# A change to a kernel

A Trainium2 kernel in raw Bass. Each change is traced through the code before it is run; then its result is given, and at the end why.

## The inputs

From the reference program:

~~~python
kernel_name = 'mk_seq_postln_d1_jaxref_r4_e1f632'
~~~

The reference program's inputs, by name, type and shape:

~~~text
L0_attn_X: float32 [8, 1024, 256]
L0_attn_W_Q: float32 [256, 256]
L0_attn_W_K: float32 [256, 256]
L0_attn_W_V: float32 [256, 256]
L0_ffn_w_gate: float32 [704, 256]
L0_ffn_w_up: float32 [704, 256]
L0_ffn_w_down: float32 [256, 704]
~~~

## The kernel

This version passes the check below. Parts that the changes do not touch are left out, as marked.

~~~python
from contextlib import ExitStack
import concourse.bass as bass
from concourse import mybir
F32 = mybir.dt.float32
F32R = mybir.dt.float32r
I32 = mybir.dt.int32
ALU = mybir.AluOpType
ACT = mybir.ActivationFunctionType
AX_X = mybir.AxisListType.X
NB = 8
L = 1024
D = 256
F = 704
P = 128
QB = 16
NT = L // P
TILES = NB * NT
DH = D // P
CW = 512
FC = 6
FP = FC * P
FH = F // 2
LAST = F - (FC - 1) * P
GAMMA = 0.9
EPS = 1e-5
DTW = 2 * L - P
MAGIC = 2.0 ** 22
SUBNORMAL = 1.5
FLOOR = SUBNORMAL * MAGIC
NO_SIGN = 0x7FFFFFFF
TIES_DOWN = 1.0 + 2.0 ** -22
MIN_SCALE = 1e-12
X_STEP = {1: 0, 5: 1}
K_STEP = {2: 0, 6: 1}
V_STEP = {3: 0, 7: 1}
Q_STEP = {4: 0, 0: 1}
LAG = 5
class Batch:
    def __init__(self, b, reg=None):
        self.b, self.reg = b, reg
    def lin(self, k, c):
        return k * self.b + c if self.reg is None else self.reg * k + (k + c)
    def odd(self, plus=0):
        return (self.b + plus) % 2 if self.reg is None else (self.reg + (1 + plus)) % 2
    def has_next(self):
        return self.reg is not None or 0 <= self.b < NB - 1
class Tile:
    def __init__(self, batch, j, lag):
        self.batch, self.off, self.lag = batch, j - lag, lag
        self.slot = (j - lag) % NT
    def n(self, k=1, c=0):
        return self.batch.lin(NT * k, k * self.off + c)
    def ok(self):
        return self.batch.reg is not None or 0 <= NT * self.batch.b + self.off < TILES
def wait(eng, sem, value):
    if not isinstance(value, int) or value > 0:
        eng.wait_ge(sem, value)
def build(nc, x, xt, wq, wk, wv, wg, wu, wd, decay, rope, ident_in, out):
# ... lines 59 to 61 left out
    with ExitStack() as ctx:
        def sb(name, shape, dt=F32):
            return ctx.enter_context(nc.sbuf_tensor(name, shape, dt))
        def ps(name, shape):
            return ctx.enter_context(nc.psum_tensor(name, shape, F32))
        def sem(name):
            return ctx.enter_context(nc.semaphore(name))
# ... lines 69 to 80 left out
        xt_h = sb("xt_h", [P, DH, CW], F32R)
        xt_l = sb("xt_l", [P, DH, CW], F32R)
# ... lines 83 to 91 left out
        xin = sb("xin", [P, DH, CW])
        xres = sb("xres", [P, D])
        prob = sb("prob", [P, L])
# ... lines 95 to 123 left out
        ps_o = ps("ps_o", [P, CW])
        ps_y = ps("ps_y", [P, CW])
# ... lines 126 to 149 left out
        xth_done = sem("xth_done")
# ... lines 151 to 161 left out
        r1_done = sem("r1_done")
# ... lines 163 to 178 left out
        hinv_done = sem("hinv_done")
# ... lines 180 to 192 left out
        xtl_done = sem("xtl_done")
# ... lines 194 to 196 left out
        wtl_done = sem("wtl_done")
# ... lines 198 to 209 left out
        wn_done = sem("wn_done")
        block = ctx.enter_context(nc.Block())
        def run_batches(eng, step, after_step=None):
            for j in range(NT):
                step(Batch(0), j)
                if after_step is not None:
                    after_step(j)
            with eng.Fori(0, NB - 2) as i:
                for j in range(NT):
                    step(Batch(None, i), j)
            for j in range(NT + LAG):
                step(Batch(NB - 1), j)
        def rotation(batch, j):
            if j in K_STEP and batch.has_next():
                return 1, K_STEP[j], 1, 2 * K_STEP[j]
            if j == 0:
                return 0, 1, 0, 3
            if j in Q_STEP and batch.has_next() and j > 0:
                return 0, 0, 1, 1
            return None
        def values_chunk(batch, j):
            return V_STEP.get(j) if batch.has_next() else None
        def projecting(batch, j):
            return rotation(batch, j) is not None or values_chunk(batch, j) is not None
        WR = FC + 2
        WG = FC + 3
        x1_flat = x1[:].rearrange("p a n -> p (a n)")
        th_flat = th[:].rearrange("p a n -> p (a n)")
        w_buffers = [decay_t[:, 0:2 * D], decay_t[:, 2 * D:4 * D], x1_flat[:, 0:2 * D], h[:, 0, 0:F], h[:, 1, 0:F],
                     x1_flat[:, 2 * D:4 * D], h[:, 0, 0:F], h[:, 1, 0:F]]
        rot_buffers = (rot_a[:], rot_b[:])
        rot_borrowed = (prob[:].rearrange("p (a n) -> p a n", a=2), h[:, :, 0:CW])
        w_load_after = {FC: 4, FC + 1: 5}
        w_magnitudes = [he[:], th_flat]
        w_scales = [hsc[:]] + [t[:, 0:3 * (F // QB)].rearrange("p (a n) -> p a n", a=3) for t in (r2, yout)]
        def w_rows(n):
            return LAST if n == FC - 1 else P
        def w_values(n):
            return w_buffers[n][0:w_rows(n), 0:2 * D if n < FC else F]
        def w_magnitude(n):
            return w_magnitudes[n % 2][0:w_rows(n), 0:2 * D if n < FC else F]
        def w_scale(n):
            return w_scales[n % 3][0:w_rows(n), :, 0:(2 * D if n < FC else F) // QB]
        def w_bank(g):
            return (ps_o if g < 5 and g % 2 == 0 else ps_y)[:].rearrange("p (a n) -> p a n", a=4)
        def w_bank_free(g):
            return g if g > 5 else g - 1
        @block.sync
        def _(sp):
            def load_chunk(batch, q):
                if batch.reg is None:
                    src = x_chunks[batch.lin(2, q)]
                else:
                    src = x_chunks[bass.ds(batch.lin(2, q), 1)].rearrange("o p a n -> (o p) a n")
                sp.dma_start(xin[:], src).then_inc(xin_in, 16)
            def tile_of(dram, tile):
                if tile.batch.reg is None:
                    return dram[tile.n()]
                return dram[bass.ds(tile.n(), 1)].rearrange("o p d -> (o p) d")
            def load_weights(n):
                if n in w_load_after:
                    sp.wait_ge(wt_done, w_load_after[n])
                if n < FC:
                    for g, w in enumerate((wg, wu)):
                        sp.dma_start(w_values(n)[:, g * D:(g + 1) * D], w[n * P:n * P + w_rows(n), :])\
                            .then_inc(w_arrived[n], 16)
                else:
                    a = n - FC
                    sp.dma_start(w_values(n), wd[a * P:(a + 1) * P, :]).then_inc(w_arrived[n], 16)
            sp.dma_start(ident[:], ident_in).then_inc(ident_arrived, 16)
            load_chunk(Batch(0), 0)
            sp.dma_start(rope_t[:], rope[0]).then_inc(rope_in, 16)
            load_weights(0)
            load_weights(1)
            sp.wait_ge(xtl_done, 1)
            load_chunk(Batch(0), 1)
            load_weights(2)
# ... lines 287 to 294 left out
            def step(batch, j):
                t = Tile(batch, j, 0)
                if t.ok():
                    wait(sp, r1_done, t.n())
                    sp.dma_start(xres[:], tile_of(x_tiles, t)).then_inc(xres_in, 16)
                if j in (0, 2) and batch.has_next():
                    wait(sp, xtl_done, batch.lin(2, 2 + j // 2))
                    load_chunk(batch, 2 + j // 2)
                if j == 1 and batch.has_next():
                    wait(sp, rotmul_done, batch.lin(8, 8))
                    sp.dma_start(rope_t[:], rope[0]).then_inc(rope_in, 16)
                if j == 5 and batch.has_next():
                    wait(sp, rotmul_done, batch.lin(8, 8 + 4))
                    sp.dma_start(rope_t[:], rope[1]).then_inc(rope_in, 16)
                t = Tile(batch, j, LAG)
                if t.ok():
                    wait(sp, y2_done, t.n(1, 1))
                    sp.dma_start(tile_of(out_tiles, t), yout[:]).then_inc(out_stored, 16)
            def after_step(j):
                if j == 0:
                    for n in range(FC, WR):
                        load_weights(n)
# ... lines 317 to 319 left out
        def _(pe):
            def product(dst, terms, last_inc, start=True, stop=True):
                n = len(terms)
                for i, (a_h, a_l, b_h, b_l) in enumerate(terms):
                    pe.matmul(dst, a_h, b_h, start=(start and i == 0), stop=False)
                    pe.matmul(dst, a_h, b_l, start=False, stop=False)
                    mm = pe.matmul(dst, a_l, b_h, start=False, stop=(stop and i == n - 1))
                if last_inc is not None:
                    mm.then_inc(last_inc, 1)
            def transposes(dst, sources, done):
                for i, src in enumerate(sources):
                    r = src.shape[0]
                    mm = pe.transpose(dst[:, i, 0:r], src, ident[0:r, 0:r])
                mm.then_inc(done, 1)
            def project(which, done):
                for m in range(2):
                    cols = slice(which * D + m * P, which * D + (m + 1) * P)
                    product(ps_g[:, m, :],
                            [(wqkv_h[:, a, cols], wqkv_l[:, a, cols], xt_h[:, a, :], xt_l[:, a, :])
                             for a in range(DH)], done if m == 1 else None)
            def values(bank):
                for n in range(4):
                    rows = slice(n * P, (n + 1) * P)
                    product(bank[:, n // 2, (n % 2) * D:(n % 2 + 1) * D],
                            [(xt_h[:, a, rows], xt_l[:, a, rows], wqkv_h[:, a, 2 * D:], wqkv_l[:, a, 2 * D:])
                             for a in range(DH)], v_done if n == 3 else None)
            def weight_transposes(g):
                if g < FC:
                    pe.wait_ge(wquant_done, g + 1)
                    sources = [w_values(g)[:, m * P:(m + 1) * P] for m in range(4)]
                else:
                    pe.wait_ge(wquant_done, WR)
                    sources = [h[:, a, c * P:(c + 1) * P] for c in (2 * (g - FC), 2 * (g - FC) + 1) for a in range(2)]
                if w_bank_free(g) > 0:
                    pe.wait_ge(wtl_done, w_bank_free(g))
                transposes(w_bank(g), sources, wt_done)
            pe.wait_ge(wqkvl_done, 1)
            pe.wait_ge(xtl_done, 1)
            project(1, k_done)
            pe.wait_ge(wqkvl_done, 3)
            values(ps_s)
            pe.wait_ge(rotmul_done, 2)
            project(0, q_done)
            pe.wait_ge(xtl_done, 2)
            pe.wait_ge(vl_done, 1)
            values(ps_s)
            pe.wait_ge(rotmul_done, 4)
            project(1, k_done)
            pe.wait_ge(ident_arrived, 16)
            for g in range(3):
                weight_transposes(g)
            def scores(batch, j, kc):
                def key(t, a, kc):
                    return t[:, bass.ds(batch.odd() * (DH * L) + (a * L + kc * CW), CW)]
                cols = slice((j % 4) * P, (j % 4 + 1) * P)
                product(ps_s[:, kc, :],
                        [(q_h[:, j // 4, a, cols], q_l[:, j // 4, a, cols], key(k_h, a, kc), key(k_l, a, kc))
                         for a in range(DH)], s_done if kc == 1 else None)
            def gate_up(r):
                for g in range(2):
                    cols = slice(r * FH, (r + 1) * FH)
                    product(ps_g[:, g, 0:FH],
                            [(xqt_h[:, a, :], xqt_l[:, a, :], wgu_h[:, a, g, cols], wgu_l[:, a, g, cols])
                             for a in range(DH)], gu_done if g == 1 else None)
            def step(batch, j):
                now, prev, gu, dn, fin = (Tile(batch, j, lag) for lag in range(5))
                if prev.ok():
                    wait(pe, decayed, prev.n(1, 1))
                    for g in range(2):
                        wait(pe, htl_done, fin.n(2, g + 1))
                        transposes(ps_t[:, g], [prob[:, n * P:(n + 1) * P] for n in range(4 * g, 4 * g + 4)], pt_done)
                rot, c_v = rotation(batch, j), values_chunk(batch, j)
                if now.ok():
# ... lines 393 to 403 left out
                if rot is not None:
                    which, c, on, _ = rot
                    wait(pe, xtl_done, batch.lin(2, 2 * on + c + 1))
                    project(which, k_done if which else q_done)
                if c_v is not None:
                    wait(pe, xtl_done, batch.lin(2, 2 + c_v + 1))
                    values(ps_g)
                if now.ok():
                    scores(batch, j, 1)
                if gu.ok():
                    wait(pe, xq_done, gu.n(1, 1))
                    wait(pe, r2_done, fin.n())
                    if isinstance(gu.n(), int) and gu.n() == 0:
                        pe.wait_ge(wtl_done, WG)
                    transposes(ps_xqt, [xv[:, a * P:(a + 1) * P] for a in range(DH)], xqt_done)
                if prev.ok():
                    vb = -1 if j == 0 else 0
                    wait(pe, ptl_done, prev.n(2, 1))
                    wait(pe, vl_done, batch.lin(2, 2 * vb + 2))
                    wait(pe, r1_done, prev.n())
                    if isinstance(prev.n(), int) and prev.n() == 0:
                        pe.wait_ge(wtl_done, 5)
                    def val(t, n):
                        return t[:, bass.ds(batch.odd(vb) * (NT * D) + n * D, D)]
                    def over_keys(tiles):
                        return [(pt_h[:, n, :], pt_l[:, n, :], val(v_h, n), val(v_l, n)) for n in tiles]
                    product(ps_o[:, 0:D], over_keys(range(NT // 2)), None, stop=False)
                    wait(pe, ptl_done, prev.n(2, 2))
                    product(ps_o[:, 0:D], over_keys(range(NT // 2, NT)), o_done, start=False)
                if gu.ok():
                    wait(pe, xqtl_done, gu.n(1, 1))
                    wait(pe, h_done, gu.n(2, 0))
                    if rot is not None:
                        wait(pe, rotmul_done, batch.lin(8, 8 * rot[2] + 2 * rot[3] + 2))
# ... lines 438 to 440 left out
                if fin.ok():
                    wait(pe, htl_done, fin.n(2, 2))
                    wait(pe, r2_done, fin.n())
                    if gu.ok():
                        wait(pe, xqtl_done, gu.n(1, 1))
                    product(ps_y[:, 0:D], [(ht_h[:, n, :], ht_l[:, n, :], wd_h[:, n, :], wd_l[:, n, :])
                                           for n in range(FC)], y_done)
                if dn.ok():
                    wait(pe, hq_done, dn.n(1, 1))
                    if prev.ok():
                        wait(pe, ptl_done, prev.n(2, 2))
                    transposes(ps_t[:, 0], [h[:, dn.slot % 2, n * P:(n + 1) * P] for n in range(4)], ht_done)
                    transposes(ps_t[:, 1], [h[:, dn.slot % 2, n * P:(n + 1) * P] for n in range(4, FC)], ht_done)
                if gu.ok():
                    wait(pe, h_done, gu.n(2, 1))
                    gate_up(1)
            def after_step(j):
                for g in {0: (3, 4), 1: range(5, WG)}.get(j, ()):
                    weight_transposes(g)
            run_batches(pe, step, after_step)
        @block.scalar
        def _(act):
            def xt_high():
                nc.scalar.copy(xt_h[:], xin[:]).then_inc(xth_done, 1)
            def v_high(odd, c):
                nc.scalar.copy(v_h[:, bass.ds(odd * (NT * D) + c * 4 * D, 4 * D)],
                               ps_g[:].rearrange("p a n -> p (a n)")).then_inc(vh_done, 1)
            def rotated_high(which, odd, c, src=rot_buffers[0]):
                if which:
                    for a in range(DH):
                        ins = nc.scalar.copy(k_h[:, bass.ds(odd * (DH * L) + (a * L + c * CW), CW)],
                                             src[:, a, :])
                else:
                    ins = nc.scalar.copy(q_h[:, c], src)
                ins.then_inc(kqh_done, 1)
            def weight_magnitude(n):
                act.wait_ge(wn_done, n + 1)
                if n >= 2:
                    act.wait_ge(wgrid_done, n - 1)
                nc.scalar.activation(w_magnitude(n), w_values(n), ACT.Abs, scale=MAGIC).then_inc(wabs_done, 1)
            def weight_high(g):
                act.wait_ge(wt_done, g + 1)
                if g < FC:
                    r = w_rows(g)
                    dst = wgu_h[:, :, :, g * P:g * P + r].rearrange("p a g n -> p g a n")
                    src = w_bank(g).rearrange("p (g a) n -> p g a n", g=2)[:, :, :, 0:r]
                else:
                    m = g - FC
                    dst = wd_h[:, 2 * m:2 * m + 2, :].rearrange("p c (a n) -> p c a n", a=2)
                    src = w_bank(g).rearrange("p (c a) n -> p c a n", c=2)
                nc.scalar.copy(dst, src).then_inc(wth_done, 1)
            def first_rotated(n, which, c, src=rot_buffers[0]):
                act.wait_ge(rot_done, 2 * n)
                rotated_high(which, 0, c, src)
            for n, (w, dst) in enumerate(((wk, prob[:, 0:2 * D]), (wq, prob[:, 2 * D:4 * D]),
                                          (wv, th_flat[:, 0:2 * D]))):
                act.dma_start(dst.rearrange("p (a n) -> p a n", a=DH), w.rearrange("(a p) n -> p a n", p=P))\
                    .then_inc(wqkv_arrived[n], 16)
            for n, (src, at) in enumerate(((prob[:, 0:2 * D], slice(D, 2 * D)), (prob[:, 2 * D:4 * D], slice(0, D)),
                                           (th_flat[:, 0:2 * D], slice(2 * D, 3 * D)))):
                act.wait_ge(wqkv_arrived[n], 16)
                act.copy(wqkv_h[:, :, at], src.rearrange("p (a n) -> p a n", a=DH)).then_inc(wqkvh_done, 1)
                if n == 0:
                    act.wait_ge(xin_in, 16)
                    xt_high()
            weight_magnitude(0)
            act.wait_ge(wqkvl_done, 3)
            weight_magnitude(1)
            act.wait_ge(v_done, 1)
            nc.scalar.copy(v_h[:, 0:4 * D], ps_s[:].rearrange("p a n -> p (a n)")).then_inc(vh_done, 1)
            first_rotated(1, 1, 0)
            act.wait_ge(q_done, 1)
            act.wait_ge(xin_in, 32)
            xt_high()
            first_rotated(2, 0, 0, rot_borrowed[0])
            act.wait_ge(v_done, 2)
            nc.scalar.copy(v_h[:, 4 * D:8 * D], ps_s[:].rearrange("p a n -> p (a n)")).then_inc(vh_done, 1)
            weight_magnitude(2)
            weight_high(0)
            weight_high(1)
            first_rotated(3, 1, 1)
            weight_high(2)
            weight_magnitude(3)
            weight_magnitude(4)
            def step(batch, j):
                now, prev, gu, dn, _, end = (Tile(batch, j, lag) for lag in range(6))
                def tanh(tile, r):
                    wait(act, gu_done, tile.n(2, r + 1))
                    wait(act, h_done, tile.n(2, r - 1))
                    if isinstance(tile.n(), int) and tile.n() == 0:
                        act.wait_ge(wgrid_done, WR)
                    nc.scalar.activation(th[:, r, :], ps_g[:, 0, 0:FH], ACT.Tanh, scale=0.5).then_inc(tanh_done, 1)
                if dn.ok():
                    tanh(dn, 1)
                if prev.ok():
                    wait(act, o_done, prev.n())
# ... lines 537 to 544 left out
                def high_of_turned():
                    which, c, on, n = turned
                    wait(act, rot_done, batch.lin(8, 8 * on + 2 * n + 2))
                    wait(act, s_done, batch.lin(NT, 4 if which == 0 and on else 0))
                    rotated_high(which, batch.odd(on), c)
                if turned is not None and projecting(batch, j):
                    high_of_turned()
                def h_magnitude():
                    if dn.ok():
                        wait(act, hn_done, dn.n(1, 1))
                        wait(act, hgrid_done, dn.n())
                        if isinstance(dn.n(), int) and dn.n() == 0:
                            act.wait_ge(wgrid_done, WR)
                        nc.scalar.activation(he[:], h[:, dn.slot % 2, 0:F], ACT.Abs).then_inc(habs_done, 1)
                c = values_chunk(batch, j)
# ... lines 560 to 563 left out
                def x1_high():
                    if gu.ok():
                        wait(act, xqt_done, gu.n(1, 1))
                        wait(act, gu_done, gu.n(2, 0))
                        nc.scalar.copy(xqt_h[:], ps_xqt).then_inc(xqth_done, 1)
# ... lines 569 to 573 left out
                def exponential():
                    if now.ok():
                        wait(act, max_done, now.n(1, 1))
                        wait(act, pt_done, now.n(2, 0))
                        wait(act, rinv_done, now.n(1, -1))
                        if j == 0 and batch.b == 0 and batch.reg is None:
                            act.wait_ge(wqkvl_done, 2)
                        nc.scalar.activation(prob[:], ps_s[:].rearrange("p a n -> p (a n)"), ACT.Exp,
                                             bias=nmax[:, now.slot % 2:now.slot % 2 + 1], scale=1.0,
                                             accum_out=esum[:, now.slot % 2:now.slot % 2 + 1])\
                            .then_inc(exp_done, 1)
# ... lines 585 to 595 left out
                if end.ok():
                    wait(act, nm2_done, end.n(1, 1))
                    wait(act, out_stored, end.n(16))
                    nc.scalar.activation(yout[:], r2[:], ACT.Identity, bias=nm2[:, 0:1],
                                         scale=rs2[:, 0:1]).then_inc(y2_done, 1)
                if turned is not None and not projecting(batch, j):
                    high_of_turned()
                if dn.ok():
                    wait(act, y_done, dn.n())
                    wait(act, ht_done, dn.n(2, 1))
                    nc.scalar.copy(ht_h[:, 0:4, :], ps_t[:, 0]).then_inc(hth_done, 1)
                    wait(act, ht_done, dn.n(2, 2))
                    nc.scalar.copy(ht_h[:, 4:FC, :], ps_t[:, 1, 0:2]).then_inc(hth_done, 1)
            def after_step(j):
                if j == 0:
                    weight_high(3)
                    weight_high(4)
                    for n in range(5, WR):
                        weight_magnitude(n)
                elif j == 1:
                    for g in range(5, WG):
                        weight_high(g)
            run_batches(act, step, after_step)
        @block.vector
        def _(dve):
            tt = nc.vector.tensor_tensor
            stt = nc.vector.scalar_tensor_tensor
            def blocks(t):
                return t.rearrange("p (n k) -> p n k", k=QB)
            def v_low(odd, c):
                at = bass.ds(odd * (NT * D) + c * 4 * D, 4 * D)
                tt(v_l[:, at], ps_g[:].rearrange("p a n -> p (a n)"), v_h[:, at].bitcast(F32), ALU.subtract)\
                    .then_inc(vl_done, 1)
            def rot_mul(w, i, dst=rot_buffers):
                tab = rope_t[:, 2 * w + i, :].unsqueeze(1).to_broadcast([P, 2, CW])
                tt(dst[i], ps_g[:], tab, ALU.mult).then_inc(rotmul_done, 1)
            def block_max(src, sc, done):
                nc.vector.tensor_reduce(sc[:, 2, :], blocks(src), AX_X, ALU.max,
                                        apply_absolute_value=True).then_inc(done, 1)
            def block_scales(sc, done, sign=1):
                nc.vector.tensor_scalar(sc[:, 1, :], sc[:, 2, :], TIES_DOWN / 6.0, MIN_SCALE, ALU.mult, ALU.max)
                nc.vector.tensor_scalar(sc[:, 0, :], sc[:, 2, :], sign / 6.0, sign * MIN_SCALE, ALU.mult,
                                        ALU.max if sign > 0 else ALU.min)\
                    .then_inc(done, 1)
            def reciprocals(sc, done):
                nc.vector.reciprocal(sc[:, 1, :], sc[:, 1, :]).then_inc(done, 1)
            def probs_low(tile, g):
                wait(dve, pth_done, tile.n(2, g + 1))
                tt(pt_l[:, 4 * g:4 * g + 4, :], ps_t[:, g], pt_h[:, 4 * g:4 * g + 4, :].bitcast(F32),
                   ALU.subtract).then_inc(ptl_done, 1)
            def h_low(tile, g):
                lo, n = ((0, 4), (4, 2))[g]
                wait(dve, hth_done, tile.n(2, g + 1))
                tt(ht_l[:, lo:lo + n, :], ps_t[:, g, 0:n], ht_h[:, lo:lo + n, :].bitcast(F32),
                   ALU.subtract).then_inc(htl_done, 1)
            def magic(e, done):
                nc.vector.tensor_scalar(e, e, SUBNORMAL, MAGIC, ALU.max, ALU.mult).then_inc(done, 1)
            def weight_units(rounds):
                for n in rounds:
                    dve.wait_ge(w_arrived[n], 32 if n < FC else 16)
                    if n >= 3:
                        dve.wait_ge(wquant_done, n - 2)
                    block_max(w_values(n), w_scale(n), hmax_done)
                for n in rounds:
                    dve.wait_ge(hmax_done, n + 1)
                    block_scales(w_scale(n), hscale_done, -1)
                for n in rounds:
                    dve.wait_ge(hscale_done, n + 1)
                    reciprocals(w_scale(n), hinv_done)
                for n in rounds:
                    v, sc = w_values(n), w_scale(n)
                    dve.wait_ge(hinv_done, n + 1)
                    tt(blocks(v), blocks(v), sc[:, 1, :].unsqueeze(2).to_broadcast([v.shape[0], sc.shape[2], QB]),
                       ALU.mult).then_inc(wn_done, 1)
            def weight_grid(rounds):
                for n in rounds:
                    dve.wait_ge(wabs_done, n + 1)
                    stt(out=w_values(n), in0=w_magnitude(n), scalar=FLOOR, in1=w_values(n), op0=ALU.max,
                        op1=ALU.add).then_inc(wshift_done, 1)
                for n in rounds:
                    dve.wait_ge(wshift_done, n + 1)
                    stt(out=w_values(n), in0=w_magnitude(n), scalar=FLOOR, in1=w_values(n), op0=ALU.max,
                        op1=ALU.subtract).then_inc(wgrid_done, 1)
            def weight_low(g):
                dve.wait_ge(wth_done, g + 1)
                if g < FC:
                    r = w_rows(g)
                    dst = wgu_l[:, :, :, g * P:g * P + r].rearrange("p a g n -> p g a n")
                    hi = wgu_h[:, :, :, g * P:g * P + r].rearrange("p a g n -> p g a n")
                    src = w_bank(g).rearrange("p (g a) n -> p g a n", g=2)[:, :, :, 0:r]
                else:
                    m = g - FC
                    dst = wd_l[:, 2 * m:2 * m + 2, :].rearrange("p c (a n) -> p c a n", a=2)
                    hi = wd_h[:, 2 * m:2 * m + 2, :].rearrange("p c (a n) -> p c a n", a=2)
                    src = w_bank(g).rearrange("p (c a) n -> p c a n", c=2)
                tt(dst, src, hi.bitcast(F32), ALU.subtract).then_inc(wtl_done, 1)
            def first_rotation(n, which, dst=rot_buffers):
                dve.wait_ge(rope_in, 16 * (1 if n < 3 else 2))
                dve.wait_ge(k_done if which else q_done, 2 if n == 3 else 1)
                if n == 3:
                    dve.wait_ge(kql_done, 1)
                rot_mul(which, 0, dst)
                rot_mul(which, 1, dst)
            def first_values_low(c):
                dve.wait_ge(vh_done, c + 1)
                at = slice(c * 4 * D, (c + 1) * 4 * D)
                tt(v_l[:, at], ps_s[:].rearrange("p a n -> p (a n)"), v_h[:, at].bitcast(F32), ALU.subtract)\
                    .then_inc(vl_done, 1)
            nc.vector.memset(h[:, :, F:FP], 0.0).then_inc(pad_zero, 1)
            for n, (src, at) in enumerate(((prob[:, 0:2 * D], slice(D, 2 * D)), (prob[:, 2 * D:4 * D], slice(0, D)),
                                           (th_flat[:, 0:2 * D], slice(2 * D, 3 * D)))):
                dve.wait_ge(wqkvh_done, n + 1)
                tt(wqkv_l[:, :, at], src.rearrange("p (a n) -> p a n", a=DH), wqkv_h[:, :, at].bitcast(F32),
                   ALU.subtract).then_inc(wqkvl_done, 1)
                if n == 0:
                    dve.wait_ge(xth_done, 1)
                    tt(xt_l[:], xin[:], xt_h[:].bitcast(F32), ALU.subtract).then_inc(xtl_done, 1)
            weight_units((0, 1))
            first_rotation(1, 1)
            first_values_low(0)
            first_rotation(2, 0, rot_borrowed)
            dve.wait_ge(xth_done, 2)
            tt(xt_l[:], xin[:], xt_h[:].bitcast(F32), ALU.subtract).then_inc(xtl_done, 1)
            weight_grid((0, 1))
            weight_units((2,))
            first_values_low(1)
            first_rotation(3, 1)
            dve.wait_ge(rotmul_done, 6)
            tt(rot_a[:, 0, :], rot_a[:, 0, :], rot_b[:, 1, :], ALU.subtract).then_inc(rot_done, 1)
            tt(rot_a[:, 1, :], rot_a[:, 1, :], rot_b[:, 0, :], ALU.add).then_inc(rot_done, 1)
            weight_grid((2,))
            dve.wait_ge(kqh_done, 3)
            for a in range(DH):
                at = slice(a * L + CW, a * L + 2 * CW)
                ins = tt(k_l[:, at], rot_a[:, a, :], k_h[:, at].bitcast(F32), ALU.subtract)
            ins.then_inc(kql_done, 1)
            weight_low(0)
            weight_low(1)
            weight_units((3,))
            weight_low(2)
            weight_grid((3,))
            weight_units((4,))
            weight_grid((4,))
            def step(batch, j):
                now, prev, gu, dn, fin, end = (Tile(batch, j, lag) for lag in range(6))
                rot, c_v = rotation(batch, j), values_chunk(batch, j)
                def silu(tile, r):
                    wait(dve, tanh_done, tile.n(2, r + 1))
                    stt(out=th[:, r, :], in0=th[:, r, :], scalar=1.0, in1=ps_g[:, 0, 0:FH],
                        op0=ALU.add, op1=ALU.mult).then_inc(silu_done, 1)
                    wait(dve, silu_done, tile.n(2, r + 1))
                    wait(dve, ht_done, tile.n(2, -2))
                    if isinstance(tile.n(), int) and tile.n() < 2:
                        dve.wait_ge(wt_done, WG)
                    stt(out=h[:, tile.slot % 2, r * FH:(r + 1) * FH], in0=th[:, r, :], scalar=0.5,
                        in1=ps_g[:, 1, 0:FH], op0=ALU.mult, op1=ALU.mult).then_inc(h_done, 1)
                if dn.ok():
                    silu(dn, 1)
                hv = h[:, dn.slot % 2, 0:F]
                def h_max():
                    if dn.ok():
                        wait(dve, h_done, dn.n(2, 2))
                        wait(dve, hq_done, dn.n())
                        block_max(hv, hsc, hmax_done)
                def h_scales():
                    if dn.ok():
                        wait(dve, hmax_done, dn.n(1, WR + 1))
                        block_scales(hsc, hscale_done)
                def h_reciprocals():
                    if dn.ok():
                        wait(dve, hscale_done, dn.n(1, WR + 1))
                        reciprocals(hsc, hinv_done)
                def x_shift():
                    if gu.ok():
                        wait(dve, xabs_done, gu.n(1, 1))
                        stt(out=xv[:], in0=xe[:], scalar=FLOOR, in1=xv[:], op0=ALU.max, op1=ALU.add)\
                            .then_inc(xshift_done, 1)
                def x_grid():
                    if gu.ok():
                        wait(dve, xshift_done, gu.n(1, 1))
                        stt(out=xv[:], in0=xe[:], scalar=FLOOR, in1=xv[:], op0=ALU.max, op1=ALU.subtract)\
                            .then_inc(xgrid_done, 1)
                def xqt_low():
                    if gu.ok():
                        wait(dve, xqth_done, gu.n(1, 1))
                        tt(xqt_l[:], ps_xqt, xqt_h[:].bitcast(F32), ALU.subtract).then_inc(xqtl_done, 1)
                def row_max():
                    if prev.ok():
                        wait(dve, exp_done, prev.n(1, 1))
                        nc.vector.reciprocal(rinv[:], esum[:, prev.slot % 2:prev.slot % 2 + 1])\
                            .then_inc(rinv_done, 1)
                    if now.ok():
                        wait(dve, s_done, now.n(1, 1))
                        wait(dve, exp_done, now.n(1, -1))
                        nc.vector.tensor_reduce(nmax[:, now.slot % 2:now.slot % 2 + 1],
                                                ps_s[:].rearrange("p a n -> p (a n)"), AX_X, ALU.max,
                                                negate=True).then_inc(max_done, 1)
                def h_magic():
                    if dn.ok():
                        wait(dve, habs_done, dn.n(1, 1))
                        magic(he[:], hmagic_done)
                def h_shift():
                    if dn.ok():
                        wait(dve, hmagic_done, dn.n(1, 1))
                        tt(hv, hv, he[:], ALU.add).then_inc(hshift_done, 1)
                if projecting(batch, j):
                    h_max()
# ... lines 803 to 826 left out
                else:
# ... lines 828 to 840 left out
                    if dn.ok():
                        wait(dve, hshift_done, dn.n(1, 1))
                        tt(hv, hv, he[:], ALU.subtract).then_inc(hgrid_done, 1)
                if prev.ok():
                    wait(dve, rinv_done, prev.n(1, 1))
                    wait(dve, xres_in, prev.n(16, 16))
                    wait(dve, o_done, prev.n(1, 1))
                    stt(out=r1[:], in0=ps_o[:, 0:D], scalar=rinv[:, 0:1], in1=xres[:],
                        op0=ALU.mult, op1=ALU.add).then_inc(r1_done, 1)
                    wait(dve, r1_done, prev.n(1, 1))
                    nc.vector.bn_stats(st1[:], r1[:]).then_inc(st1_done, 1)
                    wait(dve, st1_done, prev.n(1, 1))
# ... lines 853 to 863 left out
                if prev.ok():
                    wait(dve, rs1_done, prev.n(1, 1))
                    nc.vector.tensor_scalar(x1[:, prev.slot % 4, :], r1[:], mv1[:, 0:1], rs1[:, 0:1],
                                            ALU.subtract, ALU.mult).then_inc(x1_done, 1)
                if fin.ok():
                    wait(dve, y_done, fin.n(1, 1))
                    wait(dve, y2_done, fin.n())
                    tt(r2[:], ps_y[:, 0:D], x1[:, fin.slot % 4, :], ALU.add).then_inc(r2_done, 1)
                if prev.ok():
                    wait(dve, x1_done, prev.n(1, 1))
# ... lines 874 to 886 left out
                    block_scales(xsc, xscale_done, -1)
                if fin.ok():
                    nc.vector.bn_aggr(mv2[:], st2[:]).then_inc(mv2_done, 1)
                if prev.ok():
                    wait(dve, xscale_done, prev.n(1, 1))
                    reciprocals(xsc, xinv_done)
                if fin.ok():
                    wait(dve, mv2_done, fin.n(1, 1))
                    wait(dve, rs2_done, fin.n())
                    nc.vector.tensor_scalar(ve2[:], mv2[:, 1:2], EPS, None, ALU.add).then_inc(ve2_done, 1)
            def after_step(j):
                if j == 0:
                    weight_units((5,))
                    weight_low(3)
                    weight_low(4)
                    weight_grid((5,))
                    weight_units((6, 7))
                    weight_grid((6, 7))
                elif j == 1:
                    for g in range(5, WG):
                        weight_low(g)
            run_batches(dve, step, after_step)
        @block.gpsimd
        def _(pool):
            tt = nc.gpsimd.tensor_tensor
            def blocks(t):
                return t.rearrange("p (n k) -> p n k", k=QB)
            def rotate_even(n, bufs=rot_buffers):
                wait(pool, rotmul_done, n)
                tt(bufs[0][:, 0, :], bufs[0][:, 0, :], bufs[1][:, 1, :], ALU.subtract).then_inc(rot_done, 1)
            def rotate_odd(bufs=rot_buffers):
                tt(bufs[0][:, 1, :], bufs[0][:, 1, :], bufs[1][:, 0, :], ALU.add).then_inc(rot_done, 1)
            def rotated_low(which, odd, c, src=rot_buffers[0]):
                if which:
                    for a in range(DH):
                        at = bass.ds(odd * (DH * L) + (a * L + c * CW), CW)
                        ins = tt(k_l[:, at], src[:, a, :], k_h[:, at].bitcast(F32), ALU.subtract)
                else:
                    ins = tt(q_l[:, c], src, q_h[:, c].bitcast(F32), ALU.subtract)
                ins.then_inc(kql_done, 1)
            nc.gpsimd.memset(mhalf[:], -0.5).then_inc(mhalf_set, 1)
            def times_scale(dst, src, sc, which):
                n = src.shape[1] // QB
                return tt(blocks(dst), blocks(src), sc[:, which, :].unsqueeze(2).to_broadcast([P, n, QB]), ALU.mult)
            def weight_values(n):
                pool.wait_ge(wgrid_done, n + 1)
                v, sc = w_values(n), w_scale(n)
                tt(blocks(v), blocks(v), sc[:, 0, :].unsqueeze(2).to_broadcast([v.shape[0], sc.shape[2], QB]),
                   ALU.mult).then_inc(wquant_done, 1)
            rotate_even(2)
            rotate_odd()
            pool.wait_ge(kqh_done, 1)
            rotated_low(1, 0, 0)
            rotate_even(4, rot_borrowed)
            rotate_odd(rot_borrowed)
            weight_values(0)
            pool.wait_ge(kqh_done, 2)
            rotated_low(0, 0, 0, rot_borrowed[0])
            for n in range(1, 5):
                weight_values(n)
            pool.wait_ge(mhalf_set, 1)
            pool.wait_ge(decay_arrived, 16)
            def step(batch, j):
                now, prev, gu, dn, fin = (Tile(batch, j, lag) for lag in range(5))
                rot = rotation(batch, j)
                turned = rotation(batch, j - 1)
                hv = h[:, dn.slot % 2, 0:F]
                def h_units():
                    if dn.ok():
                        wait(pool, hinv_done, dn.n(1, WR + 1))
                        times_scale(hv, hv, hsc, 1).then_inc(hn_done, 1)
                def x_quantised():
                    if gu.ok():
                        wait(pool, xgrid_done, gu.n(1, 1))
                        times_scale(xv[:], xv[:], xsc, 0).then_inc(xq_done, 1)
                def low_of_turned():
                    which, c, on, n = turned
                    wait(pool, kqh_done, batch.lin(4, 4 * on + n + 1))
                    rotated_low(which, batch.odd(on), c)
                if projecting(batch, j):
                    if turned is not None:
                        rotate_odd()
                    h_units()
                    x_quantised()
                    if turned is not None:
                        low_of_turned()
                else:
                    x_quantised()
                    h_units()
                    if turned is not None:
                        rotate_odd()
                if j in X_STEP and batch.has_next():
                    wait(pool, xth_done, batch.lin(2, 2 + X_STEP[j] + 1))
                    tt(xt_l[:], xin[:], xt_h[:].bitcast(F32), ALU.subtract).then_inc(xtl_done, 1)
                if dn.ok() and projecting(batch, j):
                    wait(pool, hshift_done, dn.n(1, 1))
                    tt(hv, hv, he[:], ALU.subtract).then_inc(hgrid_done, 1)
                if dn.ok():
                    wait(pool, hgrid_done, dn.n(1, 1))
                    times_scale(hv, hv, hsc, 0).then_inc(hq_done, 1)
                if prev.ok():
                    wait(pool, ve1_done, prev.n(1, 1))
                    wait(pool, x1_done, prev.n())
                    tt(rs1[:], ve1[:], mhalf[:], ALU.pow).then_inc(rs1_done, 1)
                if now.ok():
                    wait(pool, exp_done, now.n(1, 1))
                    lo = L - P - P * j
                    tt(prob[:], prob[:], decay_t[:, lo:lo + L], ALU.mult).then_inc(decayed, 1)
                if prev.ok():
                    wait(pool, xinv_done, prev.n(1, 1))
                    wait(pool, xqt_done, prev.n())
                    times_scale(xv[:], x1[:, prev.slot % 4, :], xsc, 1).then_inc(xn_done, 1)
                if fin.ok():
                    wait(pool, ve2_done, fin.n(1, 1))
                    wait(pool, y2_done, fin.n())
                    tt(rs2[:], ve2[:], mhalf[:], ALU.pow).then_inc(rs2_done, 1)
                if turned is not None and not projecting(batch, j):
                    low_of_turned()
                if rot is not None:
                    rotate_even(batch.lin(8, 8 * rot[2] + 2 * rot[3] + 2))
            def after_step(j):
                if j == 0:
                    for n in range(5, WR):
                        weight_values(n)
            run_batches(pool, step, after_step)
def tables():
    import numpy as np
    f = np.float32
    c = np.arange(DTW)[None, :]
    p = np.arange(P)[:, None]
    decay = np.power(f(GAMMA), np.abs(p - c + (L - P)).astype(f)).astype(f)
    half = D // 2
    scale_vec = ((np.arange(0, D, 2, dtype=f) + f(0.4 * D)) / f(1.4 * D)).astype(f)
    power = (np.arange(L, dtype=f) / f(512.0)).astype(f)
    scale = np.power(scale_vec[None, :], power[:, None]).astype(f)
    inv_freq = (f(1.0) / np.power(f(10000.0), np.arange(half, dtype=f) / f(half))).astype(f)
    angle = (np.arange(L, dtype=f)[:, None] * inv_freq[None, :]).astype(f)
    sin, cos = np.sin(angle).astype(f), np.cos(angle).astype(f)
    down = (f(1.0) / scale).astype(f)
    rope = np.stack([cos * scale, sin * scale, cos * down, sin * down], 0).astype(f)
    rope = rope.reshape(4, 2, CW, half).transpose(1, 3, 0, 2)
    return decay, np.ascontiguousarray(rope), np.eye(P, dtype=f)
def kernel(L0_attn_X, L0_attn_W_Q, L0_attn_W_K, L0_attn_W_V, L0_ffn_w_gate, L0_ffn_w_up, L0_ffn_w_down):
# ... lines 1030 to 1032 left out
    def even_then_odd(w):
        w = np.asarray(w)
        return np.ascontiguousarray(np.concatenate([w[:, 0::2], w[:, 1::2]], axis=1))
# ... lines 1036 to 1050 left out
    args = [nc.dram_tensor(n, a.shape, mybir.dt.from_np(a.dtype), kind="ExternalInput").ap()
            for n, a in arrays.items()]
    out = nc.dram_tensor("out", arrays["x"].shape, F32, kind="ExternalOutput").ap()
# ... lines 1054 to 1057 left out
~~~

## The check

Each version is built for the chip and then run in the instruction-level simulator with its race detector on. The run must end, and the outputs must be finite and agree with the reference within bounds. A version can fail by a data race, a semaphore race, a deadlock, NaN or inf, wrong values, a read of memory that it has not written, or a refusal by the build. The simulator fills memory that was never written with NaN and refuses most reads of bytes that still belong to an earlier tile.

## Change 1, to the kernel above

~~~diff
--- before.py
+++ after.py
@@ -251,9 +251,7 @@
         def w_scale(n):
             return w_scales[n % 3][0:w_rows(n), :, 0:(2 * D if n < FC else F) // QB]
         def w_bank(g):
-            return (ps_o if g < 5 and g % 2 == 0 else ps_y)[:].rearrange("p (a n) -> p a n", a=4)
-        def w_bank_free(g):
-            return g if g > 5 else g - 1
+            return (ps_y if g % 2 else ps_o)[:].rearrange("p (a n) -> p a n", a=4)
         @block.sync
         def _(sp):
             def load_chunk(batch, q):
@@ -350,8 +348,10 @@
                 else:
                     pe.wait_ge(wquant_done, WR)
                     sources = [h[:, a, c * P:(c + 1) * P] for c in (2 * (g - FC), 2 * (g - FC) + 1) for a in range(2)]
-                if w_bank_free(g) > 0:
-                    pe.wait_ge(wtl_done, w_bank_free(g))
+                if g >= 2:
+                    pe.wait_ge(wtl_done, g - 1)
+                if g == 4:
+                    pe.wait_ge(r1_done, 1)
                 transposes(w_bank(g), sources, wt_done)
             pe.wait_ge(wqkvl_done, 1)
             pe.wait_ge(xtl_done, 1)
@@ -366,7 +366,7 @@
             pe.wait_ge(rotmul_done, 4)
             project(1, k_done)
             pe.wait_ge(ident_arrived, 16)
-            for g in range(3):
+            for g in range(2):
                 weight_transposes(g)
             def scores(batch, j, kc):
                 def key(t, a, kc):
@@ -422,7 +422,7 @@
                     wait(pe, vl_done, batch.lin(2, 2 * vb + 2))
                     wait(pe, r1_done, prev.n())
                     if isinstance(prev.n(), int) and prev.n() == 0:
-                        pe.wait_ge(wtl_done, 5)
+                        pe.wait_ge(wtl_done, 3)
                     def val(t, n):
                         return t[:, bass.ds(batch.odd(vb) * (NT * D) + n * D, D)]
                     def over_keys(tiles):
@@ -455,7 +455,7 @@
                     wait(pe, h_done, gu.n(2, 1))
                     gate_up(1)
             def after_step(j):
-                for g in {0: (3, 4), 1: range(5, WG)}.get(j, ()):
+                for g in {0: (2, 3), 1: range(4, WG)}.get(j, ()):
                     weight_transposes(g)
             run_batches(pe, step, after_step)
         @block.scalar
@@ -519,9 +519,7 @@
             weight_high(0)
             weight_high(1)
             first_rotated(3, 1, 1)
-            weight_high(2)
             weight_magnitude(3)
-            weight_magnitude(4)
             def step(batch, j):
                 now, prev, gu, dn, _, end = (Tile(batch, j, lag) for lag in range(6))
                 def tanh(tile, r):
@@ -608,12 +606,12 @@
                     nc.scalar.copy(ht_h[:, 4:FC, :], ps_t[:, 1, 0:2]).then_inc(hth_done, 1)
             def after_step(j):
                 if j == 0:
-                    weight_high(3)
-                    weight_high(4)
-                    for n in range(5, WR):
+                    for g in (2, 3):
+                        weight_high(g)
+                    for n in range(4, WR):
                         weight_magnitude(n)
                 elif j == 1:
-                    for g in range(5, WG):
+                    for g in range(4, WG):
                         weight_high(g)
             run_batches(act, step, after_step)
         @block.vector
@@ -663,6 +661,8 @@
                     dve.wait_ge(hscale_done, n + 1)
                     reciprocals(w_scale(n), hinv_done)
                 for n in rounds:
+                    if n >= 2:
+                        continue
                     v, sc = w_values(n), w_scale(n)
                     dve.wait_ge(hinv_done, n + 1)
                     tt(blocks(v), blocks(v), sc[:, 1, :].unsqueeze(2).to_broadcast([v.shape[0], sc.shape[2], QB]),
@@ -702,15 +702,18 @@
                 tt(v_l[:, at], ps_s[:].rearrange("p a n -> p (a n)"), v_h[:, at].bitcast(F32), ALU.subtract)\
                     .then_inc(vl_done, 1)
             nc.vector.memset(h[:, :, F:FP], 0.0).then_inc(pad_zero, 1)
-            for n, (src, at) in enumerate(((prob[:, 0:2 * D], slice(D, 2 * D)), (prob[:, 2 * D:4 * D], slice(0, D)),
-                                           (th_flat[:, 0:2 * D], slice(2 * D, 3 * D)))):
+            def weight_low_qkv(n):
+                src, at = ((prob[:, 0:2 * D], slice(D, 2 * D)), (prob[:, 2 * D:4 * D], slice(0, D)),
+                           (th_flat[:, 0:2 * D], slice(2 * D, 3 * D)))[n]
                 dve.wait_ge(wqkvh_done, n + 1)
                 tt(wqkv_l[:, :, at], src.rearrange("p (a n) -> p a n", a=DH), wqkv_h[:, :, at].bitcast(F32),
                    ALU.subtract).then_inc(wqkvl_done, 1)
-                if n == 0:
-                    dve.wait_ge(xth_done, 1)
-                    tt(xt_l[:], xin[:], xt_h[:].bitcast(F32), ALU.subtract).then_inc(xtl_done, 1)
+            weight_low_qkv(0)
+            dve.wait_ge(xth_done, 1)
+            tt(xt_l[:], xin[:], xt_h[:].bitcast(F32), ALU.subtract).then_inc(xtl_done, 1)
+            weight_low_qkv(1)
             weight_units((0, 1))
+            weight_low_qkv(2)
             first_rotation(1, 1)
             first_values_low(0)
             first_rotation(2, 0, rot_borrowed)
@@ -732,10 +735,7 @@
             weight_low(0)
             weight_low(1)
             weight_units((3,))
-            weight_low(2)
             weight_grid((3,))
-            weight_units((4,))
-            weight_grid((4,))
             def step(batch, j):
                 now, prev, gu, dn, fin, end = (Tile(batch, j, lag) for lag in range(6))
                 rot, c_v = rotation(batch, j), values_chunk(batch, j)
@@ -896,14 +896,14 @@
                     nc.vector.tensor_scalar(ve2[:], mv2[:, 1:2], EPS, None, ALU.add).then_inc(ve2_done, 1)
             def after_step(j):
                 if j == 0:
-                    weight_units((5,))
+                    weight_units((4, 5))
+                    weight_low(2)
                     weight_low(3)
-                    weight_low(4)
-                    weight_grid((5,))
+                    weight_grid((4, 5))
                     weight_units((6, 7))
                     weight_grid((6, 7))
                 elif j == 1:
-                    for g in range(5, WG):
+                    for g in range(4, WG):
                         weight_low(g)
             run_batches(dve, step, after_step)
         @block.gpsimd
@@ -928,6 +928,11 @@
             def times_scale(dst, src, sc, which):
                 n = src.shape[1] // QB
                 return tt(blocks(dst), blocks(src), sc[:, which, :].unsqueeze(2).to_broadcast([P, n, QB]), ALU.mult)
+            def weight_units(n):
+                v, sc = w_values(n), w_scale(n)
+                pool.wait_ge(hinv_done, n + 1)
+                tt(blocks(v), blocks(v), sc[:, 1, :].unsqueeze(2).to_broadcast([v.shape[0], sc.shape[2], QB]),
+                   ALU.mult).then_inc(wn_done, 1)
             def weight_values(n):
                 pool.wait_ge(wgrid_done, n + 1)
                 v, sc = w_values(n), w_scale(n)
@@ -942,7 +947,9 @@
             weight_values(0)
             pool.wait_ge(kqh_done, 2)
             rotated_low(0, 0, 0, rot_borrowed[0])
-            for n in range(1, 5):
+            weight_values(1)
+            for n in (2, 3):
+                weight_units(n)
                 weight_values(n)
             pool.wait_ge(mhalf_set, 1)
             pool.wait_ge(decay_arrived, 16)
@@ -1006,8 +1013,14 @@
                     rotate_even(batch.lin(8, 8 * rot[2] + 2 * rot[3] + 2))
             def after_step(j):
                 if j == 0:
-                    for n in range(5, WR):
-                        weight_values(n)
+                    weight_units(4)
+                    weight_units(5)
+                    weight_values(4)
+                    weight_values(5)
+                    weight_units(6)
+                    weight_units(7)
+                    weight_values(6)
+                    weight_values(7)
             run_batches(pool, step, after_step)
 def tables():
     import numpy as np
~~~

### Trace

1. The diff, hunk by hunk.
 - `w_bank`: even g goes to ps_o and odd g to ps_y for all nine transposes; `w_bank_free` is gone.
 - PE `weight_transposes`: waits `wtl_done >= g-1` for g>=2, and `r1_done >= 1` at g=4.
 - PE prologue: transposes g=0,1 only (was 0..2).
 - PE step, tile 0 output product: `wtl_done` 3 in place of 5.
 - PE `after_step`: g=2,3 after step 0, then g=4..8 after step 1.
 - ACT prologue: drops `weight_high(2)` and `weight_magnitude(4)`; both move to `after_step`.
 - DVE `weight_units`: skips the multiply for n>=2.
 - DVE prologue: the third wqkv low part moves after `weight_units((0, 1))`; `weight_low(2)` and the units and grid of 4 leave the prologue.
 - DVE `after_step(0)`: units (4,5), low 2 and 3, grid (4,5), units (6,7), grid (6,7); after step 1, low 4..8.
 - Pool: a new `weight_units(n)` multiplies and increments `wn_done` for n=2..7, interleaved with `weight_values`.

2. Moved wqkv low part. `weight_low_qkv(2)` reads th_flat. `weight_magnitude(1)` writes th_flat, and ACT still has `act.wait_ge(wqkvl_done, 3)` ahead of it. `weight_units((0, 1))` works in decay_t with scales hsc and r2, and waits only on `w_arrived` and on its own semaphores. ACT has issued all three `wqkvh_done` copies before `weight_magnitude(0)`. That closes.

3. `wn_done` now has two sources, DVE for 1 and 2 and Pool from 3 on. Can Pool's third increment come before DVE's second? Pool unit 2 waits `hinv_done >= 3`. DVE issues that reciprocal after `weight_grid((0, 1))`, which waited `wabs_done >= 2`, and ACT raised that only after `wn_done >= 2`. The chain orders the two sources, so no semaphore race appears.

4. Pool operands. The new multiply is `tensor_tensor` over w_values(n) and w_scale(n), all SBUF (x1, h, hsc, r2, yout), so PSUM is not touched. It has the same form as `weight_values`, which already runs there. The next Pool instruction on those bytes waits `wgrid_done`, so it cannot read stale data from the first.

5. Prologue progress.
 - Pool: values(0), low of q after `kqh_done` 2, values(1), units(2) on hinv 3, values(2) on wgrid 3, units(3) on hinv 4, values(3) on wgrid 4.
 - ACT: magnitude(2) waits wn 3; then high(0), high(1) on wt 1 and 2, the rotated copy, and magnitude(3) on wn 4.
 - DVE: `weight_grid((2,))` waits wabs 3. It sits before the `kqh_done` 3 wait, so ACT can reach it. `weight_units((3,))` waits wquant 1, then grid 3 waits wabs 4.
 No cycle is found in the printed lines. The waits in front of loads 3 to 5 (SP, prologue) are partly left out, but the diff leaves those lines alone.

6. Banks after step 0. g=2 takes ps_o with wtl 1, so the low part of g=0 has been read. g=3 takes ps_y with wtl 2. In step 1 the tile 0 product writes ps_o and waits wtl 3, so g=2 has been evacuated. Tile 0 at g=4: `r1_done >= 1` means r1 has read ps_o. The bank reuse is ordered; what remains is whether these waits can be met.

7. DVE `after_step(0)`. Units (4,5): `wquant_done` 2 and 3, both available. Low 2 and 3 wait wth 3 and 4, given by ACT `weight_high(2)` and `(3)` after PE transposes 2 and 3. Grid (4,5) waits wabs 5 and 6. ACT magnitude(4) waits wn 5 and wgrid 3; magnitude(5) waits wn 6 and wgrid 4. Pool issues units 4 and 5 before values 4, so both arrive. DVE gets as far as `weight_units((6, 7))`.

8. `weight_units((6, 7))` begins with `dve.wait_ge(w_arrived[n], 16)` for n=6 and then n=7, before any later DVE work. Who raises these? SP `load_weights(n)` has `sp.wait_ge(wt_done, w_load_after[n])`, with the untouched table `w_load_after = {FC: 4, FC + 1: 5}`. Load 6 needs wt_done 4, meaning transposes g=0..3, which PE finishes after step 0. Load 7 overwrites h[:, 1], which holds weight 4, and needs wt_done 5.

9. Who supplies the fifth `wt_done`? Each `weight_transposes(g)` adds one. The total is WG=9, which matches the `dve.wait_ge(wt_done, WG)` wait in silu, and no other printed line raises `wt_done`. The counts run: prologue 2, after step 0 4, and the fifth is g=4, now issued after PE step 1. Before the change g=4 ran after step 0, with count 5 there.

10. Can PE get through step 1 while DVE sits in `after_step(0)`? In step 1 prev is tile 0, so PE runs `wait(pe, ptl_done, prev.n(2, 1))` = 1. `ptl_done` comes from DVE `probs_low` for tile 0, part of DVE's step 1 work (the call itself lies in the left-out lines of DVE's step, but tile 0 as prev exists only in step 1). Even without that wait, g=4 has the printed `pe.wait_ge(r1_done, 1)`. `r1_done` 1 is raised by the printed `stt(out=r1[:] ...)` under `if prev.ok()`, in DVE step 1. `run_batches` calls `after_step(0)` before `step(Batch(0), 1)`, so DVE cannot reach it.

11. The cycle: DVE waits w_arrived[7]; SP waits wt_done >= 5 with the value at 4; PE waits ptl_done or r1_done >= 1 with the value at 0; DVE would give either only after its wait. Could SP issue load 7 elsewhere? `load_weights` contains the wait itself, and `after_step` of SP covers `range(FC, WR)` = 6, 7. Nothing bypasses it. The engines run their streams in order, so timing does not change this.

12. Remaining places. ACT in `after_step(0)` would wait at magnitude(6) for wn 7. Pool waits at `weight_units(6)` for hinv 7, and DVE issues no reciprocal for 6 until both arrivals pass. Both simply join the stall. Scale slots: 4 uses r2 after weight 1 (wquant 2) and 5 uses yout after weight 2 (wquant 3), so nothing is overwritten early. Magnitude 4 in he waits wgrid 3 and magnitude 5 in th waits wgrid 4, which also closes.

13. Weighing. Bank reuse, the two-source `wn_done` and the moved low part all close, and no race shows before the stall. Moving transpose 4 past step 1, while load 7 still needs it and DVE still needs load 7 before step 1, makes a four-link wait cycle on every schedule. The expected first failure is a deadlock in batch 0, between steps 0 and 1.

Verdict before the run: it deadlocks (chance of passing: 2 in 100).

### Result

The version deadlocked.

~~~text
DeadlockException: Deadlock detected!
simulate(): machine quiescent with 16 timeline(s) still parked — deadlock:
  core 0 I-3696: parked on SemWait { wait: SyncWait { sync_type: semaphore, id: 192, ant_name: Some("wn_done"), wait_mode: sem_ge_imm, wait_value: Some(7), wait_reg: None }, receive_overhead_ns: 4 }
  core 0 I-466: parked on SemWait { wait: SyncWait { sync_type: semaphore, id: 142, ant_name: Some("ptl_done"), wait_mode: sem_ge_imm, wait_value: Some(1), wait_reg: None }, receive_overhead_ns: 12 }
  core 0 I-4800: parked on SemWait { wait: SyncWait { sync_type: semaphore, id: 115, ant_name: Some("w_arrived7"), wait_mode: sem_ge_imm, wait_value: Some(16), wait_reg: None }, receive_overhead_ns: 11 }
  core 0 I-6867: parked on SemWait { wait: SyncWait { sync_type: semaphore, id: 161, ant_name: Some("hinv_done"), wait_mode: sem_ge_imm, wait_value: Some(7), wait_reg: None }, receive_overhead_ns: 35 }
[cut]
~~~

## Trying a fix

Step 11 found this cycle: `w_arrived7` 16 is DVE's wait and `ptl_done` 1 is PE's. Step 12 explains `wn_done` 7 and `hinv_done` 7. The cut hides SP's line. Group 4 must be transposed, and emptied from `ps_o`, before tile 0's product; the `r1_done` wait belongs to group 6.

~~~diff
--- before.py
+++ after.py
@@ -351,5 +351,5 @@
                 if g >= 2:
                     pe.wait_ge(wtl_done, g - 1)
-                if g == 4:
+                if g == 6:
                     pe.wait_ge(r1_done, 1)
                 transposes(w_bank(g), sources, wt_done)
@@ -423,5 +423,5 @@
                     wait(pe, r1_done, prev.n())
                     if isinstance(prev.n(), int) and prev.n() == 0:
-                        pe.wait_ge(wtl_done, 3)
+                        pe.wait_ge(wtl_done, 5)
                     def val(t, n):
                         return t[:, bass.ds(batch.odd(vb) * (NT * D) + n * D, D)]
@@ -456,5 +456,5 @@
                     gate_up(1)
             def after_step(j):
-                for g in {0: (2, 3), 1: range(4, WG)}.get(j, ()):
+                for g in {0: (2, 3, 4), 1: range(5, WG)}.get(j, ()):
                     weight_transposes(g)
             run_batches(pe, step, after_step)
@@ -611,6 +611,7 @@
                     for n in range(4, WR):
                         weight_magnitude(n)
+                    weight_high(4)
                 elif j == 1:
-                    for g in range(4, WG):
+                    for g in range(5, WG):
                         weight_high(g)
             run_batches(act, step, after_step)
@@ -903,6 +904,7 @@
                     weight_units((6, 7))
                     weight_grid((6, 7))
+                    weight_low(4)
                 elif j == 1:
-                    for g in range(4, WG):
+                    for g in range(5, WG):
                         weight_low(g)
             run_batches(dve, step, after_step)
~~~

Transpose 4 needs only `wquant_done` 5 and `wtl_done` 3, both reachable before step 1, so load 7 gets its fifth `wt_done`. ACT and DVE empty group 4 before step 1, and tile 0's product waits for `wtl_done` 5. Group 6 waits for `r1_done` 1; groups 6 and 8 are emptied before tile 1's product through the `WG` wait. The main risk is a race in Pool's moved multiplies that the deadlock hid. Chance of passing: 86 in 100.

The patched version passed the check.

The run confirms that the patched version ends and agrees with the reference; it was not run on a chip. The patch cures the fault, but no hunk was tested alone. It gives up postponing group 4 past step 1 and keeps the alternating banks and Pool's multiplies. The try's "must be transposed" before tile 0's product is too strong: by the printed counts, all of weight 7's work could instead move behind step 1 (not run). No other printed place needs mending.

## Why change 1 failed

A wait is met only if the increments it counts can be issued without the waiting engine's later instructions. The code's counts decide this, with the Trainium skill's overview page: each engine runs its own instruction stream, and they meet only through semaphores. In the kernel before the change, PE's `{0: (3, 4), ...}` gave the count that load 7 needs before step 1. A chip would hang too (not run).

The trace in hindsight. The forecast was right, and by the real cause; steps 8 to 11 decided it. Step 12 also named both followers rightly. One count is false: step 13 calls the cycle "four-link", but step 11 lists three waits, DVE's, SP's and PE's, so it has three links. Step 10 placed `probs_low` for tile 0 in left-out lines; PE's parked wait agrees with that. Step 5 left SP's hidden prologue waits open; DVE's reaching weight 7's arrival settles that they were met. Step 13's view that the bank reuse, the two-source `wn_done` and the moved low part close is supported by the patched version's pass, with group 4's bank waits changed.

To carry over. When a producer step is moved later in one engine's stream, list every wait on its semaphore count, including DMA loads gated by a table such as `w_load_after`, and check that no engine must pass one of these waits, directly or through other engines, before it can give what the producer's stream waits for ahead of the producer's new place.
